# A change to a kernel

A Trainium2 kernel in Tile for eight cores. Each change is traced through the code before it is run; then its result is given, and at the end why.

## The inputs

From the reference program:

~~~python
kernel_name = 'mk_macaron_d1_jaxref_r8_0dc3fc'
~~~

The reference program's inputs, by name, type and shape, before any split over the cores:

~~~text
L0_attn_hidden_states: bfloat16 [16, 256, 128]
L0_attn_Wq: bfloat16 [128, 128]
L0_attn_Wk: bfloat16 [128, 128]
L0_attn_Wv: bfloat16 [128, 128]
L0_attn_Wo: bfloat16 [128, 128]
L0_ffn_gate_w: bfloat16 [8, 128]
L0_ffn_expert_bias: bfloat16 [8]
L0_ffn_w1: bfloat16 [8, 128, 352]
L0_ffn_w2: bfloat16 [8, 352, 128]
L0_ffn_w3: bfloat16 [8, 128, 352]
~~~

## The kernel

This version passes the check below.

~~~python
import numpy as np
import concourse.tile as tile
import concourse.bass as bass
from concourse import mybir
from concourse.masks import make_identity
from concourse.libnrt import PhysicalAddress, logical_to_physical_core_id
from concourse.kernels.custom_comms.operand import get_peer_info
BF = mybir.dt.bfloat16
F32 = mybir.dt.float32
I32 = mybir.dt.int32
ACTF = mybir.ActivationFunctionType
ALU = mybir.AluOpType
AX = mybir.AxisListType
ET = mybir.EngineType
NE, D, HID = 8, 128, 352
KC = (128, 128, 96)
EPS = 1e-5
LIMIT = 255.0 * 2 ** 16
LNEXP = "natural_log_exp_and_others"
def input_shard_spec():
    return {"L0_attn_hidden_states": (("core_a", "core_b", "hbm"), None, None)}
def constants():
    t = np.zeros((128, 39), np.float32)
    for p in range(128):
        t[p, (p % 32) // 8] = 1.0
        t[p, 4:12] = np.arange(8) - 100
        t[p, 12:20] = 8.0 ** np.arange(8)
        t[p, 20] = p if p < 8 else 0
        for e in range(8):
            t[p, 21 + e] = 1.0 if p < e else (-100.0 if p == e else 0.0)
        t[p, 29] = 1.0
        t[p, 38] = -LIMIT
        if p < 8:
            t[p, 30 + p] = p
    return t
def drive(main, side, every=1):
    for _ in main:
        for _ in range(every):
            next(side, None)
    for _ in side:
        pass
def kernel(tc, ins, outs):
    nc = tc.nc
    x_d = ins["L0_attn_hidden_states"]
    out = outs[0]
    V, S, G, T = nc.vector, nc.scalar, nc.gpsimd, nc.tensor
    tab_d = nc.inline_tensor(constants(), name="ctab")
    with tc.sbuf_pool(name="const", bufs=1) as cp, tc.sbuf_pool(name="work", bufs=1) as wp, \
            tc.psum_pool(name="ps", bufs=1, reuse_waits="tile") as pp_, \
            tc.manual_schedule(engines={ET.PE, ET.DVE, ET.Activation}):
        nbufs = {"S": 4, "a": 1, "m": 1, "o": 1, "y": 1}
        turn = [0]
        def bank(shape, dt, tags):
            turn[0] += 1
            tag = tags[turn[0] % len(tags)]
            return pp_.tile(shape, dt, name="ps_" + tag, tag=tag, bufs=nbufs[tag])
        S.preload_act_table_set(LNEXP)
        xb = cp.tile([128, 4, D], BF, name="xb")
        nc.sync.dma_start(out=xb[:].rearrange("p (b c) d -> p b c d", b=2),
                          in_=x_d.rearrange("b (p c) d -> p b c d", c=2))
        gate = cp.tile([8, D], BF, name="gate")
        nc.scalar.dma_start(out=gate[:], in_=ins["L0_ffn_gate_w"][:, :])
        tab = cp.tile([128, 39], F32, name="tab")
        nc.scalar.dma_start(out=tab[:], in_=tab_d[:, :])
        bias = cp.tile([128, NE], BF, name="bias")
        nc.scalar.dma_start(out=bias[:], in_=ins["L0_ffn_expert_bias"].rearrange("(o e) -> o e", o=1).to_broadcast([128, NE]))
        w1 = cp.tile([128, NE, HID], BF, name="w1")
        w3 = cp.tile([128, NE, HID], BF, name="w3")
        w2 = cp.tile([128, NE, 3, D], BF, name="w2")
        for lo, hi_ in ((0, 4), (4, 8)):
            for t, nm in ((w1, "L0_ffn_w1"), (w3, "L0_ffn_w3")):
                nc.sync.dma_start(out=t[:, lo:hi_, :], in_=ins[nm][lo:hi_, :, :].rearrange("e d h -> d e h"))
            nc.sync.dma_start(out=w2[:, lo:hi_, 0:2, :],
                              in_=ins["L0_ffn_w2"][lo:hi_, 0:256, :].rearrange("e (p k) d -> p e k d", k=2))
            nc.sync.dma_start(out=w2[0:96, lo:hi_, 2, :],
                              in_=ins["L0_ffn_w2"][lo:hi_, 256:352, :].rearrange("e p d -> p e d"))
        wqkvo = cp.tile([128, 4, D], BF, name="wqkvo")
        for i, nm in enumerate(("Wq", "Wk", "Wv", "Wo")):
            nc.sync.dma_start(out=wqkvo[:, i, :], in_=ins["L0_attn_" + nm][:, :])
        ident = cp.tile([128, 128], BF, name="ident")
        make_identity(nc, ident[:])
        epst = cp.tile([128, 1], F32, name="epst")
        G.memset(epst[:], EPS)
        cb = cp.tile([128, 39], BF, name="cb")
        G.tensor_copy(cb[:], tab[:])
        hmask = tab[:, 0:4]
        iota = tab[:, 4:12]
        pow8 = tab[:, 12:20]
        ecol = cb[:, 20:21]
        tri = cb[:, 21:29]
        ones = cb[:, 29:30]
        ediag = cb[:, 30:38]
        huge = cb[:, 38:39]
        zero = cp.tile([128, 512], BF, name="zero")
        G.memset(zero[:], 0.0)
        mhalf = cp.tile([128, 2], F32, name="mhalf")
        G.memset(mhalf[:], -0.5)
        Pm = cp.tile([128, 8], BF, name="Pm")
        us = cp.tile([128, 1], BF, name="us")
        w8 = cp.tile([128, 1], BF, name="w8")
        sT = cp.tile([128, 512], BF, name="sT")
        for t in (Pm, us, w8, sT):
            G.memset(t[:], 0.0)
        vaug = [cp.tile([128, 2, 16, 9], BF, name="vaug%d" % b) for b in range(2)]
        for b in range(2):
            G.memset(vaug[b][:, :, :, 8:9], 1.0)
        gT = cp.tile([128, 2, NE], BF, name="gT")
        gW = cp.tile([128, 2, NE], BF, name="gW")
        x1T = [wp.tile([128, 512], BF, name="x1T%d" % b) for b in range(2)]
        wT = cp.tile([128, 4, D], BF, name="wT")
        hiT = wp.tile([128, 512], BF, name="hiT")
        hb = [wp.tile([128, 512], BF, name="hb%d" % k) for k in range(3)]
        xs = [wp.tile([128, 512], BF, name="xs%d" % i) for i in range(2)]
        ez = wp.tile([128, 4, NE], F32, name="ez")
        mk = wp.tile([128, 4, NE], BF, name="mk")
        wgt = wp.tile([128, 4, NE], BF, name="wgt")
        x1 = [wp.tile([128, 2, D], F32, name="x1_%d" % b) for b in range(2)]
        x2 = [wp.tile([128, 2, D], F32, name="x2_%d" % b) for b in range(2)]
        kT = [wp.tile([128, 256], BF, name="kT%d" % b) for b in range(2)]
        qm = [wp.tile([128, 4, 256], BF, name="qm%d" % b) for b in range(2)]
        mine = [wp.tile([128, 2, D], BF, name="mine%d" % b) for b in range(2)]
        every = [wp.tile([128, 8, 256], BF, name="every%d" % b) for b in range(2)]
        for b in range(2):
            G.memset(every[b][:], 0.0)
        ofin = [None, None]
        unsafe = [None, None]
        idle_bank = [None]
        def warm(n):
            for _ in range(n if idle_bank[0] is not None else 0):
                T.matmul(idle_bank[0][:], lhsT=ident[:], rhs=zero[:], start=True, stop=True, skip_group_check=True)
        def copy(eng):
            return S.copy if eng is S else eng.tensor_copy
        def rsqrt_act(var, n, tag):
            r = wp.tile([128, n], F32, name="rstd", tag=tag + "rs")
            S.activation(r[:], var, ACTF.Ln, bias=epst[:])
            S.activation(r[:], r[:], ACTF.Exp, scale=-0.5)
            return r
        def rsqrt_pool(var, tag):
            r = wp.tile([128, 2], F32, name="rstd", tag=tag + "rs")
            G.tensor_scalar(r[:], var, EPS, None, op0=ALU.add)
            G.tensor_tensor(r[:], r[:], mhalf[:], op=ALU.pow)
            return r
        def ln_stats(x, n, tag):
            st = wp.tile([128, n, 6], F32, name="st", tag=tag + "st")
            mv = wp.tile([128, n, 2], F32, name="mv", tag=tag + "mv")
            for c in range(n):
                V.bn_stats(st[:, c, :], x[:, c, :])
            for c in range(n):
                V.bn_aggr(mv[:, c, :], st[:, c, :])
            return mv
        def gate_prep(tags):
            gs = cp.tile([8, 1], F32, name="gs")
            V.tensor_reduce(gs[:], gate[:], axis=AX.X, op=ALU.add)
            V.tensor_scalar(gs[:], gs[:], 1.0 / D, None, op0=ALU.mult)
            gh = cp.tile([8, 2, D], BF, name="gh")
            V.tensor_scalar(gh[:, 0, :], gate[:], gs[:], None, op0=ALU.subtract)
            V.scalar_tensor_tensor(gh[:, 1, :], gate[:], gs[:], gh[:, 0, :], op0=ALU.subtract, op1=ALU.subtract)
            pg = bank([128, 2, NE], BF, tags)
            for i in range(2):
                T.transpose(pg[:, i, :], gh[:, i, :], ident[0:8, 0:8])
            V.tensor_copy(gT[:], pg[:])
        def bc(t, n):
            return t.unsqueeze(2).to_broadcast([128, n, NE])
        def transposes(srcs, dst, tags, ev):
            pt = bank([128, len(srcs) * 128], BF, tags)
            for i, s in enumerate(srcs):
                T.transpose(pt[:, i * 128:(i + 1) * 128], s, ident[:])
            warm(2)
            copy(ev)(dst, pt[:])
        def select(rstd, c0, n, key):
            cs = slice(c0, c0 + n)
            sm = wp.tile([128, n], F32, name="sm", tag=key + "sm")
            V.tensor_reduce(sm[:], ez[:, cs, :], axis=AX.X, op=ALU.add)
            sel = wp.tile([128, n, NE], F32, name="sel", tag=key + "sel")
            for c in range(n):
                V.scalar_tensor_tensor(sel[:, c, :], bias[:], sm[:, c:c + 1], ez[:, c0 + c, :], op0=ALU.mult, op1=ALU.add)
            top = wp.tile([128, n, 8], F32, name="top", tag=key + "top")
            for c in range(n):
                V.max(top[:, c, :], sel[:, c, :])
            V.tensor_tensor(mk[:, cs, :], sel[:], top[:, :, 1:2].to_broadcast([128, n, NE]), op=ALU.is_ge)
            rr = wp.tile([128, n], F32, name="rr", tag=key + "rr")
            V.reciprocal(rr[:], sm[:])
            V.tensor_tensor(rr[:], rr[:], rstd[:], op=ALU.mult)
            return rr
        def weigh(rr, c0, n):
            for c in range(n):
                V.scalar_tensor_tensor(wgt[:, c0 + c, :], ez[:, c0 + c, :], rr[:, c:c + 1], mk[:, c0 + c, :],
                                       op0=ALU.mult, op1=ALU.mult)
        def listing(rr, c0, n, key, tags, ev, res):
            pc = bank([8, 1], F32, tags)
            for c in range(4):
                T.matmul(pc[:], lhsT=mk[:, c, :], rhs=ones, start=c == 0, stop=c == 3)
            warm(1)
            V.tensor_scalar(us[0:8, :], pc[:], 0.5, None, op0=ALU.is_gt)
            weigh(rr, c0, n)
            px = bank([8, 1], F32, tags)
            T.matmul(px[:], lhsT=tri, rhs=us[:], start=True, stop=True)
            ps = bank([8, 512], BF, tags)
            for c in range(4):
                T.transpose(ps[:, c * 128:(c + 1) * 128], wgt[:, c, :], ident[:])
            warm(1)
            junk = wp.tile([8, 8], F32, name="junk", tag=key + "junk")
            with nc.allow_low_precision(reason="powers of eight"):
                V.scalar_tensor_tensor(junk[:], iota[0:8, :], px[:], pow8[0:8, :],
                                       op0=ALU.is_equal, op1=ALU.mult, accum_out=w8[0:8, :])
            V.tensor_scalar(Pm[0:8, :], iota[0:8, :], px[:], None, op0=ALU.is_equal)
            copy(ev)(sT[0:8, :], ps[:])
            pl = bank([1, 65], F32, tags)
            for b in range(2 if unsafe[0] is not None else 0):
                T.matmul(pl[:, 32 * b + 1:32 * b + 33], lhsT=huge, rhs=unsafe[b][:], start=b == 0, stop=True,
                         skip_group_check=True)
            T.matmul(pl[:, 0:1], lhsT=w8[:], rhs=ecol, start=unsafe[0] is None, stop=True, skip_group_check=True)
            warm(1)
            li = wp.tile([1, 1], I32, name="li", tag=key + "li")
            if unsafe[0] is None:
                V.tensor_copy(li[:], pl[:, 0:1])
            else:
                V.tensor_reduce(li[:], pl[:], axis=AX.X, op=ALU.max)
            res.append(li)
        def first_router(res, tags):
            xT = wp.tile([128, 512], BF, name="xT")
            transposes([xb[:, c, :] for c in range(4)], xT[:], tags, S)
            mv = ln_stats(xb, 4, "r1")
            gate_prep(tags)
            rstd = rsqrt_act(mv[:, :, 1], 4, "r1")
            lg = bank([128, 4, NE], F32, tags)
            for c in range(4):
                for j in range(2):
                    T.matmul(lg[:, c, :], lhsT=xT[:, c * 128:(c + 1) * 128], rhs=gT[:, j, :], start=j == 0, stop=j == 1)
            warm(4)
            m = wp.tile([128, 4], F32, name="m", tag="r1m")
            V.tensor_reduce(m[:], lg[:], axis=AX.X, op=ALU.max)
            z = wp.tile([128, 4, NE], F32, name="z", tag="r1z")
            V.tensor_tensor(z[:], lg[:], bc(m[:], 4), op=ALU.subtract)
            V.tensor_tensor(z[:], z[:], bc(rstd[:], 4), op=ALU.mult)
            hi = wp.tile([128, 4, D], BF, name="hi", tag="r1hi")
            for c in range(4):
                V.tensor_scalar(hi[:, c, :], xb[:, c, :], mv[:, c, 0:1], None, op0=ALU.subtract)
            S.activation(ez[:], z[:], ACTF.Exp)
            S.preload_act_table(ACTF.Silu)
            transposes([hi[:, c, :] for c in range(4)], hiT[:], tags, S)
            listing(select(rstd, 0, 4, "r1"), 0, 4, "r1", tags, S, res)
        def gate_parts(b, tags):
            xh = wp.tile([128, 2, D], BF, name="xh", tag="xh", bufs=2)
            xl = wp.tile([128, 2, D], BF, name="xl", tag="xl", bufs=2)
            G.tensor_copy(xh[:], x1[b][:])
            G.tensor_tensor(xl[:], x1[b][:], xh[:], op=ALU.subtract)
            yield
            transposes([xh[:, 0, :], xh[:, 1, :], xl[:, 0, :], xl[:, 1, :]], x1T[b][:], tags, V)
        def gate_through_wo(tags):
            pg = bank([128, NE], F32, tags)
            for j in range(2):
                T.matmul(pg[:], lhsT=wqkvo[:, 3, :], rhs=gT[:, j, :], start=j == 0, stop=j == 1)
            V.tensor_copy(gW[:, 0, :], pg[:])
            V.tensor_tensor(gW[:, 1, :], pg[:], gW[:, 0, :], op=ALU.subtract)
        def second(b, tags, ev, res, then_silu, guard=True):
            key = "s%d" % b
            o = ofin[b]
            rl = wp.tile([128, 2, 16, 1], F32, name="rl", tag="rl", bufs=2)
            V.reciprocal(rl[:], o[:, :, :, 8:9])
            if guard:
                cl = wp.tile([128, 2, 16, 1], F32, name="cl", tag="cl")
                G.tensor_scalar(cl[:], rl[:], 1e-30, 1e20, op0=ALU.max, op1=ALU.min)
                G.tensor_tensor(cl[:], cl[:], rl[:], op=ALU.subtract)
                unsafe[b] = wp.tile([128, 32], BF, name="unsafe%d" % b)
                G.tensor_scalar(unsafe[b][:], cl[:].rearrange("p a h d -> p (a h d)"), 0.0, 1.0, op0=ALU.is_equal, op1=ALU.subtract)
            ao = wp.tile([128, 2, 16, 8], BF, name="ao", tag="ao", bufs=2)
            V.tensor_tensor(ao[:].rearrange("p a h d -> p (a h) d"), o[:].rearrange("p a h d -> p (a h) d")[:, :, 0:8],
                            rl[:].rearrange("p a h d -> p (a h) d").to_broadcast([128, 32, 8]), op=ALU.mult)
            yield
            aoT = wp.tile([128, 256], BF, name="aoT", tag="aoT", bufs=2)
            transposes([ao[:, sc, :, :].rearrange("p h d -> p (h d)") for sc in range(2)], aoT[:], tags, ev)
            yield
            py = bank([128, 2, D], F32, tags)
            for sc in range(2):
                T.matmul(py[:, sc, :], lhsT=aoT[:, sc * 128:(sc + 1) * 128], rhs=wT[:, 3, :], start=True, stop=True)
            lg = bank([128, 2, NE], F32, ["y" if guard else "S"])
            for c in range(2):
                xh, xl, at = (t[:, o_ + c * 128:o_ + (c + 1) * 128] for t, o_ in ((x1T[b], 0), (x1T[b], 256), (aoT, 0)))
                terms = [(xh, gT, 0), (xh, gT, 1), (xl, gT, 0), (at, gW, 0), (at, gW, 1)]
                for i, (l, g, j) in enumerate(terms):
                    T.matmul(lg[:, c, :], lhsT=l, rhs=g[:, j, :], start=i == 0, stop=i == 4)
            warm(4)
            V.tensor_tensor(x2[b][:], py[:], x1[b][:], op=ALU.add)
            mv = ln_stats(x2[b], 2, key)
            yield
            rstd = rsqrt_pool(mv[:, :, 1], key) if guard and not then_silu else rsqrt_act(mv[:, :, 1], 2, key)
            m = wp.tile([128, 2], F32, name="m", tag=key + "m")
            V.tensor_reduce(m[:], lg[:], axis=AX.X, op=ALU.max)
            z = wp.tile([128, 2, NE], F32, name="z", tag=key + "z")
            V.tensor_tensor(z[:], lg[:], bc(m[:], 2), op=ALU.subtract)
            hi = wp.tile([128, 2, D], BF, name="hi", tag=key + "hi")
            if then_silu:
                V.tensor_tensor(z[:], z[:], bc(rstd[:], 2), op=ALU.mult)
            for c in range(2):
                V.tensor_scalar(hi[:, c, :], x2[b][:, c, :], mv[:, c, 0:1], None, op0=ALU.subtract)
            if not then_silu:
                yield
                V.tensor_tensor(z[:], z[:], bc(rstd[:], 2), op=ALU.mult)
                yield
            S.activation(ez[:, 2 * b:2 * b + 2, :], z[:], ACTF.Exp)
            if then_silu:
                S.preload_act_table(ACTF.Silu)
            pt = bank([128, 256], BF, tags)
            for c in range(2):
                T.transpose(pt[:, c * 128:(c + 1) * 128], hi[:, c, :], ident[:])
            warm(4)
            yield
            rr = select(rstd, 2 * b, 2, key)
            if then_silu:
                copy(ev)(hiT[:, b * 256:(b + 1) * 256], pt[:])
                listing(rr, 2, 2, key, tags, S, res)
            else:
                yield
                copy(ev)(hiT[:, b * 256:(b + 1) * 256], pt[:])
                weigh(rr, 0, 2)
        why = "expert numbers and their count, made on chip from one-hot rows"
        def ffn(li, tags, yout, otherwise=None):
            pick = Pm if li is not None else ident
            def scaled(i):
                sb = bank([128, 512], F32, tags)
                T.matmul(sb[:], lhsT=pick[:, i:i + 1].to_broadcast([128, 128]), rhs=sT[:], start=True, stop=True)
                if i:
                    sc = wp.tile([128, 512], BF, name="sc", tag="sc", bufs=2)
                    S.copy(sc[:], sb[:])
                    return sc
                return sb
            def scale(i, sb):
                V.tensor_tensor(xs[i % 2][:], hiT[:], sb[:], op=ALU.mult)
            scale(0, scaled(0))
            if li is not None:
                W = nc.values_load(li[0:1, 0:1], engines=[ET.PE, ET.DVE, ET.Activation], min_val=0, max_val=2 ** 31 - 1,
                                   skip_runtime_bounds_check_because=why)
                ids = [(W >> (3 * i)) & 7 for i in range(8)]
                yout.append(bank([128, 4, D], F32, ["y"]))
            else:
                ids = list(range(8))
            y = yout[0]
            def mm2(e, k, first):
                M = KC[k]
                for c in range(4):
                    T.matmul(y[:, c, :], lhsT=hb[k][0:M, c * 128:(c + 1) * 128],
                             rhs=w2[0:M, bass.ds(e, 1), k, :].rearrange("p o d -> p (o d)"),
                             start=first and k == 0 and c == 0, stop=True, skip_group_check=True)
            def block(i):
                sb = None
                for k in range(3):
                    M = KC[k]
                    pair = tuple(bank([128, 512], F32, tags) for _ in range(2))
                    for dst, w in zip(pair, (w1, w3)):
                        wk = w[:, bass.ds(ids[i], 1), k:256:2] if k < 2 else w[:, bass.ds(ids[i], 1), 256:352]
                        T.matmul(dst[0:M, :], lhsT=wk.rearrange("p o d -> p (o d)"), rhs=xs[i % 2][:], start=True, stop=True)
                    sl = wp.tile([128, 512], BF, name="sl", tag="sl", bufs=3)
                    S.activation(sl[0:M, :], pair[0][0:M, :], ACTF.Silu)
                    if k == 0 and i < 7:
                        sb = scaled(i + 1)
                    if i > 0:
                        mm2(ids[i - 1], k, i == 1)
                    if k == 1 and i < 7:
                        scale(i + 1, sb)
                    V.tensor_tensor(hb[k][0:M, :], sl[0:M, :], pair[1][0:M, :], op=ALU.mult)
                    yield
            def deep(i):
                with tc.If(W > 8 ** i - 1, preferred_fallthrough_block=False) as c:
                    for _ in block(i):
                        pass
                    if i < 7:
                        deep(i + 1)
                    else:
                        for k in range(3):
                            mm2(ids[7], k, False)
                        if otherwise is not None:
                            with tc.If(W > int(LIMIT) - 1, preferred_fallthrough_block=False):
                                otherwise()
                with c.Else():
                    for k in range(3):
                        mm2(ids[i - 1], k, False)
            yield
            yield from block(0)
            yield from block(1)
            yield from block(2)
            if li is not None:
                deep(3)
            else:
                for i in range(3, 8):
                    yield from block(i)
                for k in range(3):
                    mm2(7, k, False)
        def prep(b, y, tags, idle):
            V.scalar_tensor_tensor(x1[b][:], y[:, 2 * b:2 * b + 2, :], 0.5, xb[:, 2 * b:2 * b + 2, :], op0=ALU.mult, op1=ALU.add)
            mv = ln_stats(x1[b], 2, "at%d" % b)
            yield
            rstd = rsqrt_act(mv[:, :, 1], 2, "at%d" % b) if idle else rsqrt_pool(mv[:, :, 1], "at%d" % b)
            yield
            xn = wp.tile([128, 2, D], BF, name="xn", tag="xn", bufs=2)
            for c in range(2):
                V.tensor_scalar(xn[:, c, :], x1[b][:, c, :], mv[:, c, 0:1], rstd[:, c:c + 1], op0=ALU.subtract, op1=ALU.mult)
            yield
            xnT = wp.tile([128, 256], BF, name="xnT", tag="xnT", bufs=2)
            transposes([xn[:, 0, :], xn[:, 1, :]], xnT[:], tags, S if idle else V)
            yield
            pq = bank([128, 256], F32, tags)
            pk = bank([128, 256], F32, tags)
            T.matmul(pq[:], lhsT=wT[:, 0, :], rhs=xnT[:], start=True, stop=True)
            T.matmul(pk[:], lhsT=wT[:, 1, :], rhs=xnT[:], start=True, stop=True)
            qT = wp.tile([128, 256], BF, name="qT", tag="qT", bufs=2)
            V.tensor_copy(qT[:], pq[:])
            copy(S if idle else V)(kT[b][:], pk[:])
            if not idle:
                yield
            for j in range(4):
                V.tensor_scalar(qm[b][:, j, :], qT[:], hmask[:, j:j + 1], None, op0=ALU.mult)
            yield
            pv = bank([128, 2, D], F32, tags)
            for c in range(2):
                T.matmul(pv[:, c, :], lhsT=xnT[:, c * 128:(c + 1) * 128], rhs=wT[:, 2, :], start=True, stop=True)
            V.tensor_copy(vaug[b][:, :, :, 0:8], pv[:].rearrange("p c (h d) -> p c h d", d=8))
        def attn():
            tiles = [(b, n, tci, gi) for b in range(2) for n in range(4) for tci in range(2) for gi in range(2)]
            sps, pts = {}, {}
            def score(t):
                b, n, tci, gi = tiles[t]
                g = n % 2 * 2 + gi
                r = slice(32 * g, 32 * g + 32)
                sps[t] = bank([128, 2, 256], F32, ["S"])
                T.matmul(sps[t][:], lhsT=kT[b][r, tci * 128: tci * 128 + 128],
                         rhs=qm[b][r, n // 2 * 2:n // 2 * 2 + 2, :], start=True, stop=True)
            def pv(b, n, q):
                gi, jj = q // 2, q % 2
                h = 4 * (n % 2 * 2 + gi) + 2 * (n // 2) + jj
                first = n == 0 and q == 0
                if first:
                    ofin[b] = bank([128, 2, 16, 9], F32, ["o"])
                o = ofin[b]
                for sc in range(2):
                    for tci in range(2):
                        T.matmul(o[:, sc, h, :], lhsT=pts[b, n, tci, gi][:, jj, sc * 128:(sc + 1) * 128],
                                 rhs=vaug[b][:, tci, h, :], start=first and sc == 0 and tci == 0,
                                 stop=tci == 1, skip_group_check=True)
            for t in range(4):
                score(t)
            yield
            for t in range(32):
                b, n, tci, gi = tiles[t]
                pe = wp.tile([128, 2, 256], BF, name="pe", tag="pe", bufs=12)
                S.activation(pe[:], sps[t][:], ACTF.Exp, scale=float(1 / np.sqrt(8)))
                pts[tiles[t]] = pe
                if t % 2:
                    for u in (t + 3, t + 4):
                        if u < 32:
                            score(u)
                    if t % 16 >= 4:
                        for u in (t - 5, t - 4):
                            pv(u // 16, u % 16 // 4, u % 4)
                if t == 15 or t == 31:
                    for u in range(t - 3, t + 1):
                        pv(b, 3, u % 4)
                yield
        def attn_with_max(b):
            ofin[b] = o = bank([128, 2, 16, 9], F32, ["o"])
            first = True
            for g in range(4):
                r = slice(32 * g, 32 * g + 32)
                for j in range(4):
                    for sc in range(2):
                        ss = slice(sc * 128, sc * 128 + 128)
                        s_ = bank([128, 256], F32, ["S"])
                        T.matmul(s_[:], lhsT=qm[b][r, j, ss], rhs=kT[b][r, :], start=True, stop=True)
                        top = wp.tile([128, 1], F32, name="rowmax", tag="rowmax", bufs=2)
                        V.tensor_reduce(top[:], s_[:], axis=AX.X, op=ALU.max)
                        V.tensor_scalar(top[:], top[:], -float(1 / np.sqrt(8)), None, op0=ALU.mult)
                        p_ = wp.tile([128, 256], BF, name="prow", tag="prow", bufs=2)
                        S.activation(p_[:], s_[:], ACTF.Exp, scale=float(1 / np.sqrt(8)), bias=top[:])
                        pT = wp.tile([128, 256], BF, name="pT", tag="pT", bufs=2)
                        transposes([p_[:, 0:128], p_[:, 128:256]], pT[:], ["m", "a"], V)
                        for tci in range(2):
                            T.matmul(o[:, sc, 4 * g + j, :], lhsT=pT[:, tci * 128:(tci + 1) * 128],
                                     rhs=vaug[b][:, tci, 4 * g + j, :], start=first, stop=tci == 1,
                                     skip_group_check=True)
                            first = False
        def chain(*gens):
            for g in gens:
                yield from g
        def step(g, n=1):
            for _ in range(n):
                next(g, None)
        wide = ["S", "S", "S", "S", "a", "m", "o"]
        busy = ["m", "a"]
        r1 = []
        idle_bank[0] = bank([128, 512], F32, ["y"])
        warm(2)
        first_router(r1, ["m", "o", "S"])
        idle_bank[0] = None
        ys = []
        f0 = ffn(r1[0], wide, ys)
        step(f0, 7)
        pw = bank([128, 512], BF, ["o"])
        for i in range(4):
            T.transpose(pw[:, i * 128:(i + 1) * 128], wqkvo[:, i, :], ident[:])
        S.copy(wT[:], pw[:])
        gate_through_wo(["m"])
        step(f0, 99)
        S.preload_act_table_set(LNEXP)
        at = attn()
        p0 = prep(0, ys[0], ["m", "o", "a"], True)
        p1 = chain(prep(1, ys[0], busy, False), gate_parts(1, busy))
        g0 = gate_parts(0, busy)
        r2 = []
        step(p0, 3)
        step(p1)
        step(p0, 2)
        step(at)
        s0 = second(0, busy, V, r2, False)
        side = {0: [p0, p1, g0], 1: [p1], 3: [p1], 5: [p1], 6: [p1], 8: [g0], 10: [p1], 11: [p1], 13: [p1],
                17: [s0], 19: [s0], 21: [s0], 22: [s0], 24: [s0], 27: [s0], 28: [s0], 30: [s0]}
        for t in range(32):
            for g in side.get(t, ()):
                step(g)
            step(at)
        ys, ys2 = [], []
        step(at, 99)
        step(s0, 99)
        idle_bank[0] = bank([128, 512], F32, ["S"])
        warm(2)
        s1 = second(1, ["m", "o", "a"], V, r2, True)
        step(s1, 99)
        idle_bank[0] = None
        def from_attention():
            S.preload_act_table_set(LNEXP)
            for b in range(2):
                attn_with_max(b)
                for _ in second(b, ["m", "a"], V, [], b == 1, False):
                    pass
            for _ in ffn(None, wide, ys2):
                pass
        f1 = ffn(r2[0], wide, ys2, from_attention)
        step(f1, 99)
        for b in range(2):
            V.scalar_tensor_tensor(mine[b][:], ys2[0][:, 2 * b:2 * b + 2, :], 0.5, x2[b][:], op0=ALU.mult, op1=ALU.add)
        ov = out.rearrange("(r b) (p c) d -> b r p c d", b=2, c=2)
        for b in range(2):
            (nc.sync, S)[b].dma_start(out=ov[b, 0], in_=mine[b][:])
        with tc.collective(replica_groups=[list(range(8))], shared_outs=[e[:] for e in every], sems=2) as cc:
            for arm in tc.SwitchCoreId([ET.Pool]):
                me = arm.logical % 8
                first = arm.logical - me
                chip = [PhysicalAddress.from_phys(logical_to_physical_core_id(first + r, arm.node_id_4),
                                                  node_id=arm.node_id_4) for r in range(8)]
                to = get_peer_info(chip[me], chip[0])
                for b in range(2 if me else 0):
                    cc.remote_dma(every[b][:, me, :], mine[b][:].rearrange("p c d -> p (c d)"), remote_sem=cc.sems[b],
                                  pid=chip[0].pnc, routing_id=chip[0].rid, dma_engine_mask=to.peer_dma_mask)
                if me == 0:
                    cc.wait_entry_barrier(synchronizes=[])
                    n = sum(bin(get_peer_info(c, chip[0]).peer_dma_mask).count("1") for c in chip[1:])
                    for b in range(2):
                        cc.wait_inc(cc.sems[b], n, acquire=[every[b][:]])
        for b in range(2):
            ev_ = every[b][:].rearrange("p r (c d) -> p r c d", c=2)
            for h, eng in enumerate((nc.sync, S)):
                lo, hi_ = ((1, 4), (4, 8))[h]
                eng.dma_start(out=ov[b, lo:hi_].rearrange("r p c d -> p r (c d)"),
                              in_=ev_[:, lo:hi_].rearrange("p r c d -> p r (c d)"))
~~~

## The check

Each version is built for the chip and then run in the instruction-level simulator with its race detector on. The run must end, and the outputs must be finite and agree with the reference within bounds. A version can fail by a data race, a semaphore race, a deadlock, NaN or inf, wrong values, a read of memory that it has not written, or a refusal by the build. The simulator fills memory that was never written with NaN and refuses most reads of bytes that still belong to an earlier tile. Tile gives a tile its slot at its first write; tiles of one tag take their slots in the order in which the code first writes them, while other ready work may be reordered; a deadlock over slots is found when the kernel is built.

## Change 1, to the kernel above

~~~diff
--- before.py
+++ after.py
@@ -107,6 +107,7 @@
         gT = cp.tile([128, 2, NE], BF, name="gT")
         gW = cp.tile([128, 2, NE], BF, name="gW")
         x1T = [wp.tile([128, 512], BF, name="x1T%d" % b) for b in range(2)]
+        wo = cp.tile([128, D], BF, name="wo")
         wT = cp.tile([128, 4, D], BF, name="wT")
         hiT = wp.tile([128, 512], BF, name="hiT")
         hb = [wp.tile([128, 512], BF, name="hb%d" % k) for k in range(3)]
@@ -127,7 +128,7 @@
         idle_bank = [None]
         def warm(n):
             for _ in range(n if idle_bank[0] is not None else 0):
-                T.matmul(idle_bank[0][:], lhsT=ident[:], rhs=zero[:], start=True, stop=True, skip_group_check=True)
+                T.matmul(idle_bank[0][:, 0:128], lhsT=ident[:], rhs=zero[:, 0:128], start=True, stop=True, skip_group_check=True)
         def copy(eng):
             return S.copy if eng is S else eng.tensor_copy
         def rsqrt_act(var, n, tag):
@@ -140,77 +141,86 @@
             G.tensor_scalar(r[:], var, EPS, None, op0=ALU.add)
             G.tensor_tensor(r[:], r[:], mhalf[:], op=ALU.pow)
             return r
-        def ln_stats(x, n, tag):
+        def ln_stats(x, n, tag, between=None):
             st = wp.tile([128, n, 6], F32, name="st", tag=tag + "st")
             mv = wp.tile([128, n, 2], F32, name="mv", tag=tag + "mv")
             for c in range(n):
                 V.bn_stats(st[:, c, :], x[:, c, :])
+            if between is not None:
+                between()
             for c in range(n):
                 V.bn_aggr(mv[:, c, :], st[:, c, :])
             return mv
-        def gate_prep(tags):
+        def gate_mean():
             gs = cp.tile([8, 1], F32, name="gs")
-            V.tensor_reduce(gs[:], gate[:], axis=AX.X, op=ALU.add)
-            V.tensor_scalar(gs[:], gs[:], 1.0 / D, None, op0=ALU.mult)
+            gj = cp.tile([8, D], F32, name="gj")
+            S.activation(gj[:], gate[:], ACTF.Identity, scale=1.0 / D, accum_out=gs[:])
+            return gs
+        def gate_prep(gs, tags):
             gh = cp.tile([8, 2, D], BF, name="gh")
             V.tensor_scalar(gh[:, 0, :], gate[:], gs[:], None, op0=ALU.subtract)
             V.scalar_tensor_tensor(gh[:, 1, :], gate[:], gs[:], gh[:, 0, :], op0=ALU.subtract, op1=ALU.subtract)
             pg = bank([128, 2, NE], BF, tags)
             for i in range(2):
                 T.transpose(pg[:, i, :], gh[:, i, :], ident[0:8, 0:8])
-            V.tensor_copy(gT[:], pg[:])
+            return pg
         def bc(t, n):
             return t.unsqueeze(2).to_broadcast([128, n, NE])
         def transposes(srcs, dst, tags, ev):
             pt = bank([128, len(srcs) * 128], BF, tags)
             for i, s in enumerate(srcs):
                 T.transpose(pt[:, i * 128:(i + 1) * 128], s, ident[:])
-            warm(2)
+            warm(3)
             copy(ev)(dst, pt[:])
         def select(rstd, c0, n, key):
             cs = slice(c0, c0 + n)
             sm = wp.tile([128, n], F32, name="sm", tag=key + "sm")
             V.tensor_reduce(sm[:], ez[:, cs, :], axis=AX.X, op=ALU.add)
             sel = wp.tile([128, n, NE], F32, name="sel", tag=key + "sel")
+            rr = wp.tile([128, n], F32, name="rr", tag=key + "rr")
+            V.reciprocal(rr[:], sm[:])
             for c in range(n):
                 V.scalar_tensor_tensor(sel[:, c, :], bias[:], sm[:, c:c + 1], ez[:, c0 + c, :], op0=ALU.mult, op1=ALU.add)
             top = wp.tile([128, n, 8], F32, name="top", tag=key + "top")
             for c in range(n):
                 V.max(top[:, c, :], sel[:, c, :])
             V.tensor_tensor(mk[:, cs, :], sel[:], top[:, :, 1:2].to_broadcast([128, n, NE]), op=ALU.is_ge)
-            rr = wp.tile([128, n], F32, name="rr", tag=key + "rr")
-            V.reciprocal(rr[:], sm[:])
             V.tensor_tensor(rr[:], rr[:], rstd[:], op=ALU.mult)
             return rr
         def weigh(rr, c0, n):
             for c in range(n):
                 V.scalar_tensor_tensor(wgt[:, c0 + c, :], ez[:, c0 + c, :], rr[:, c:c + 1], mk[:, c0 + c, :],
                                        op0=ALU.mult, op1=ALU.mult)
-        def listing(rr, c0, n, key, tags, ev, res):
+        def weights_out(c0, tags, ev):
+            ps = bank([8, 256], BF, tags)
+            for c in range(2):
+                T.transpose(ps[:, c * 128:(c + 1) * 128], wgt[:, c0 + c, :], ident[:])
+            copy(ev)(sT[0:8, c0 * 128:c0 * 128 + 256], ps[:])
+        def listing(rr, c0, n, key, tags, ev, res, after=None):
             pc = bank([8, 1], F32, tags)
             for c in range(4):
                 T.matmul(pc[:], lhsT=mk[:, c, :], rhs=ones, start=c == 0, stop=c == 3)
-            warm(1)
+            warm(2)
+            weigh(rr, c0, n)
             V.tensor_scalar(us[0:8, :], pc[:], 0.5, None, op0=ALU.is_gt)
-            weigh(rr, c0, n)
+            for c in range(c0, 4, 2):
+                weights_out(c, ["S"], ev)
             px = bank([8, 1], F32, tags)
             T.matmul(px[:], lhsT=tri, rhs=us[:], start=True, stop=True)
-            ps = bank([8, 512], BF, tags)
-            for c in range(4):
-                T.transpose(ps[:, c * 128:(c + 1) * 128], wgt[:, c, :], ident[:])
-            warm(1)
+            warm(2)
             junk = wp.tile([8, 8], F32, name="junk", tag=key + "junk")
             with nc.allow_low_precision(reason="powers of eight"):
                 V.scalar_tensor_tensor(junk[:], iota[0:8, :], px[:], pow8[0:8, :],
                                        op0=ALU.is_equal, op1=ALU.mult, accum_out=w8[0:8, :])
             V.tensor_scalar(Pm[0:8, :], iota[0:8, :], px[:], None, op0=ALU.is_equal)
-            copy(ev)(sT[0:8, :], ps[:])
+            if after is not None:
+                after()
             pl = bank([1, 65], F32, tags)
             for b in range(2 if unsafe[0] is not None else 0):
                 T.matmul(pl[:, 32 * b + 1:32 * b + 33], lhsT=huge, rhs=unsafe[b][:], start=b == 0, stop=True,
                          skip_group_check=True)
             T.matmul(pl[:, 0:1], lhsT=w8[:], rhs=ecol, start=unsafe[0] is None, stop=True, skip_group_check=True)
-            warm(1)
+            warm(2)
             li = wp.tile([1, 1], I32, name="li", tag=key + "li")
             if unsafe[0] is None:
                 V.tensor_copy(li[:], pl[:, 0:1])
@@ -218,28 +228,35 @@
                 V.tensor_reduce(li[:], pl[:], axis=AX.X, op=ALU.max)
             res.append(li)
         def first_router(res, tags):
+            gs = gate_mean()
             xT = wp.tile([128, 512], BF, name="xT")
             transposes([xb[:, c, :] for c in range(4)], xT[:], tags, S)
-            mv = ln_stats(xb, 4, "r1")
-            gate_prep(tags)
+            pgs = []
+            mv = ln_stats(xb, 4, "r1", lambda: pgs.append(gate_prep(gs, tags)))
+            V.tensor_copy(gT[:], pgs[0][:])
             rstd = rsqrt_act(mv[:, :, 1], 4, "r1")
+            warm(4)
             lg = bank([128, 4, NE], F32, tags)
             for c in range(4):
                 for j in range(2):
                     T.matmul(lg[:, c, :], lhsT=xT[:, c * 128:(c + 1) * 128], rhs=gT[:, j, :], start=j == 0, stop=j == 1)
-            warm(4)
+            warm(14)
             m = wp.tile([128, 4], F32, name="m", tag="r1m")
             V.tensor_reduce(m[:], lg[:], axis=AX.X, op=ALU.max)
             z = wp.tile([128, 4, NE], F32, name="z", tag="r1z")
             V.tensor_tensor(z[:], lg[:], bc(m[:], 4), op=ALU.subtract)
             V.tensor_tensor(z[:], z[:], bc(rstd[:], 4), op=ALU.mult)
-            hi = wp.tile([128, 4, D], BF, name="hi", tag="r1hi")
-            for c in range(4):
-                V.tensor_scalar(hi[:, c, :], xb[:, c, :], mv[:, c, 0:1], None, op0=ALU.subtract)
             S.activation(ez[:], z[:], ACTF.Exp)
             S.preload_act_table(ACTF.Silu)
-            transposes([hi[:, c, :] for c in range(4)], hiT[:], tags, S)
-            listing(select(rstd, 0, 4, "r1"), 0, 4, "r1", tags, S, res)
+            hi = wp.tile([128, 4, D], BF, name="hi", tag="r1hi")
+            def centre(cs):
+                for c in cs:
+                    V.tensor_scalar(hi[:, c, :], xb[:, c, :], mv[:, c, 0:1], None, op0=ALU.subtract)
+            centre((0, 1))
+            rr = select(rstd, 0, 4, "r1")
+            centre((2, 3))
+            listing(rr, 0, 4, "r1", tags, S, res,
+                    lambda: transposes([hi[:, c, :] for c in range(4)], hiT[:], tags, S))
         def gate_parts(b, tags):
             xh = wp.tile([128, 2, D], BF, name="xh", tag="xh", bufs=2)
             xl = wp.tile([128, 2, D], BF, name="xl", tag="xl", bufs=2)
@@ -247,26 +264,33 @@
             G.tensor_tensor(xl[:], x1[b][:], xh[:], op=ALU.subtract)
             yield
             transposes([xh[:, 0, :], xh[:, 1, :], xl[:, 0, :], xl[:, 1, :]], x1T[b][:], tags, V)
+        def reorder_wo():
+            for n in range(4):
+                c = 64 * (n % 2) + 16 * (n // 2)
+                G.tensor_copy(wo[:, 32 * n:32 * n + 32].rearrange("p (g c) -> p g c", g=2),
+                              wqkvo[:, 3, c:c + 64].rearrange("p (g c) -> p g c", g=2)[:, :, 0:16] if c + 64 <= D else
+                              wqkvo[:, 3, 64:128].rearrange("p (g c) -> p g c", g=2)[:, :, 16:32])
         def gate_through_wo(tags):
             pg = bank([128, NE], F32, tags)
             for j in range(2):
-                T.matmul(pg[:], lhsT=wqkvo[:, 3, :], rhs=gT[:, j, :], start=j == 0, stop=j == 1)
+                T.matmul(pg[:], lhsT=wo[:], rhs=gT[:, j, :], start=j == 0, stop=j == 1)
             V.tensor_copy(gW[:, 0, :], pg[:])
             V.tensor_tensor(gW[:, 1, :], pg[:], gW[:, 0, :], op=ALU.subtract)
         def second(b, tags, ev, res, then_silu, guard=True):
             key = "s%d" % b
             o = ofin[b]
             rl = wp.tile([128, 2, 16, 1], F32, name="rl", tag="rl", bufs=2)
-            V.reciprocal(rl[:], o[:, :, :, 8:9])
+            ao = wp.tile([128, 2, 16, 8], BF, name="ao", tag="ao", bufs=2)
+            for hs in (slice(0, 12), slice(12, 16)):
+                V.reciprocal(rl[:, :, hs, :], o[:, :, hs, 8:9])
+                w_ = hs.stop - hs.start
+                V.tensor_tensor(ao[:, :, hs, :], o[:, :, hs, 0:8], rl[:, :, hs, :].to_broadcast([128, 2, w_, 8]), op=ALU.mult)
             if guard:
                 cl = wp.tile([128, 2, 16, 1], F32, name="cl", tag="cl")
                 G.tensor_scalar(cl[:], rl[:], 1e-30, 1e20, op0=ALU.max, op1=ALU.min)
                 G.tensor_tensor(cl[:], cl[:], rl[:], op=ALU.subtract)
                 unsafe[b] = wp.tile([128, 32], BF, name="unsafe%d" % b)
                 G.tensor_scalar(unsafe[b][:], cl[:].rearrange("p a h d -> p (a h d)"), 0.0, 1.0, op0=ALU.is_equal, op1=ALU.subtract)
-            ao = wp.tile([128, 2, 16, 8], BF, name="ao", tag="ao", bufs=2)
-            V.tensor_tensor(ao[:].rearrange("p a h d -> p (a h) d"), o[:].rearrange("p a h d -> p (a h) d")[:, :, 0:8],
-                            rl[:].rearrange("p a h d -> p (a h) d").to_broadcast([128, 32, 8]), op=ALU.mult)
             yield
             aoT = wp.tile([128, 256], BF, name="aoT", tag="aoT", bufs=2)
             transposes([ao[:, sc, :, :].rearrange("p h d -> p (h d)") for sc in range(2)], aoT[:], tags, ev)
@@ -280,7 +304,7 @@
                 terms = [(xh, gT, 0), (xh, gT, 1), (xl, gT, 0), (at, gW, 0), (at, gW, 1)]
                 for i, (l, g, j) in enumerate(terms):
                     T.matmul(lg[:, c, :], lhsT=l, rhs=g[:, j, :], start=i == 0, stop=i == 4)
-            warm(4)
+            warm(15)
             V.tensor_tensor(x2[b][:], py[:], x1[b][:], op=ALU.add)
             mv = ln_stats(x2[b], 2, key)
             yield
@@ -301,19 +325,20 @@
             S.activation(ez[:, 2 * b:2 * b + 2, :], z[:], ACTF.Exp)
             if then_silu:
                 S.preload_act_table(ACTF.Silu)
-            pt = bank([128, 256], BF, tags)
+            pt = bank([128, 256], BF, ["S"] if then_silu else tags)
             for c in range(2):
                 T.transpose(pt[:, c * 128:(c + 1) * 128], hi[:, c, :], ident[:])
-            warm(4)
+            warm(6)
             yield
             rr = select(rstd, 2 * b, 2, key)
             if then_silu:
-                copy(ev)(hiT[:, b * 256:(b + 1) * 256], pt[:])
-                listing(rr, 2, 2, key, tags, S, res)
+                listing(rr, 2, 2, key, tags, S, res, lambda: copy(ev)(hiT[:, b * 256:(b + 1) * 256], pt[:]))
             else:
                 yield
                 copy(ev)(hiT[:, b * 256:(b + 1) * 256], pt[:])
                 weigh(rr, 0, 2)
+                yield
+                weights_out(0, tags, V)
         why = "expert numbers and their count, made on chip from one-hot rows"
         def ffn(li, tags, yout, otherwise=None):
             pick = Pm if li is not None else ident
@@ -325,8 +350,10 @@
                     S.copy(sc[:], sb[:])
                     return sc
                 return sb
+            halves = (slice(0, 256), slice(256, 512))
             def scale(i, sb):
-                V.tensor_tensor(xs[i % 2][:], hiT[:], sb[:], op=ALU.mult)
+                for r in (halves if i == 0 else (slice(0, 512),)):
+                    V.tensor_tensor(xs[i % 2][:, r], hiT[:, r], sb[:, r], op=ALU.mult)
             scale(0, scaled(0))
             if li is not None:
                 W = nc.values_load(li[0:1, 0:1], engines=[ET.PE, ET.DVE, ET.Activation], min_val=0, max_val=2 ** 31 - 1,
@@ -347,9 +374,10 @@
                 for k in range(3):
                     M = KC[k]
                     pair = tuple(bank([128, 512], F32, tags) for _ in range(2))
-                    for dst, w in zip(pair, (w1, w3)):
-                        wk = w[:, bass.ds(ids[i], 1), k:256:2] if k < 2 else w[:, bass.ds(ids[i], 1), 256:352]
-                        T.matmul(dst[0:M, :], lhsT=wk.rearrange("p o d -> p (o d)"), rhs=xs[i % 2][:], start=True, stop=True)
+                    for r in (halves if i == k == 0 else (slice(0, 512),)):
+                        for dst, w in zip(pair, (w1, w3)):
+                            wk = w[:, bass.ds(ids[i], 1), k:256:2] if k < 2 else w[:, bass.ds(ids[i], 1), 256:352]
+                            T.matmul(dst[0:M, r], lhsT=wk.rearrange("p o d -> p (o d)"), rhs=xs[i % 2][:, r], start=True, stop=True)
                     sl = wp.tile([128, 512], BF, name="sl", tag="sl", bufs=3)
                     S.activation(sl[0:M, :], pair[0][0:M, :], ACTF.Silu)
                     if k == 0 and i < 7:
@@ -434,7 +462,7 @@
                 o = ofin[b]
                 for sc in range(2):
                     for tci in range(2):
-                        T.matmul(o[:, sc, h, :], lhsT=pts[b, n, tci, gi][:, jj, sc * 128:(sc + 1) * 128],
+                        T.matmul(o[:, sc, 4 * n + q, :], lhsT=pts[b, n, tci, gi][:, jj, sc * 128:(sc + 1) * 128],
                                  rhs=vaug[b][:, tci, h, :], start=first and sc == 0 and tci == 0,
                                  stop=tci == 1, skip_group_check=True)
             for t in range(4):
@@ -473,8 +501,9 @@
                         S.activation(p_[:], s_[:], ACTF.Exp, scale=float(1 / np.sqrt(8)), bias=top[:])
                         pT = wp.tile([128, 256], BF, name="pT", tag="pT", bufs=2)
                         transposes([p_[:, 0:128], p_[:, 128:256]], pT[:], ["m", "a"], V)
+                        at_ = 8 * (j // 2) + 4 * (g // 2) + 2 * (g % 2) + j % 2
                         for tci in range(2):
-                            T.matmul(o[:, sc, 4 * g + j, :], lhsT=pT[:, tci * 128:(tci + 1) * 128],
+                            T.matmul(o[:, sc, at_, :], lhsT=pT[:, tci * 128:(tci + 1) * 128],
                                      rhs=vaug[b][:, tci, 4 * g + j, :], start=first, stop=tci == 1,
                                      skip_group_check=True)
                             first = False
@@ -488,15 +517,16 @@
         busy = ["m", "a"]
         r1 = []
         idle_bank[0] = bank([128, 512], F32, ["y"])
-        warm(2)
+        warm(8)
         first_router(r1, ["m", "o", "S"])
         idle_bank[0] = None
         ys = []
         f0 = ffn(r1[0], wide, ys)
         step(f0, 7)
+        reorder_wo()
         pw = bank([128, 512], BF, ["o"])
         for i in range(4):
-            T.transpose(pw[:, i * 128:(i + 1) * 128], wqkvo[:, i, :], ident[:])
+            T.transpose(pw[:, i * 128:(i + 1) * 128], wqkvo[:, i, :] if i < 3 else wo[:], ident[:])
         S.copy(wT[:], pw[:])
         gate_through_wo(["m"])
         step(f0, 99)
@@ -512,7 +542,7 @@
         step(at)
         s0 = second(0, busy, V, r2, False)
         side = {0: [p0, p1, g0], 1: [p1], 3: [p1], 5: [p1], 6: [p1], 8: [g0], 10: [p1], 11: [p1], 13: [p1],
-                17: [s0], 19: [s0], 21: [s0], 22: [s0], 24: [s0], 27: [s0], 28: [s0], 30: [s0]}
+                17: [s0], 19: [s0], 21: [s0], 22: [s0], 24: [s0], 26: [s0], 27: [s0], 29: [s0], 31: [s0]}
         for t in range(32):
             for g in side.get(t, ()):
                 step(g)
@@ -521,7 +551,7 @@
         step(at, 99)
         step(s0, 99)
         idle_bank[0] = bank([128, 512], F32, ["S"])
-        warm(2)
+        warm(4)
         s1 = second(1, ["m", "o", "a"], V, r2, True)
         step(s1, 99)
         idle_bank[0] = None
~~~

### Trace

1. Hunks in order.
 - `wo`: new SBUF tile [128,128] bf16.
 - `warm`: writes columns 0:128 of the idle bank.
 - `ln_stats`: takes a `between` callback.
 - `gate_mean`: the ScalarE accumulator gives `gs`; new `gj` [8,128] fp32.
 - `gate_prep`: returns `pg`.
 - `select`: reciprocal moved up.
 - `weights_out`: replaces the 512-wide `ps` by [8,256] banks.
 - `listing`: new order and an `after` callback.
 - `first_router`: reordered.
 - `reorder_wo`, `gate_through_wo`: permuted columns.
 - `second`: reciprocal and product in two head ranges, `pt` on tag "S", one more yield.
 - `ffn`: first scale and first matmuls in halves.
 - `pv` and `attn_with_max`: head positions in `o`.
 - `side`: nine entries for `s0`; warm counts.

2. Head order. `pv` has q = 2gi+jj, h = 8(n%2)+4gi+2(n//2)+jj, and now writes slot 4n+q while still reading `vaug[b][:, tci, h, :]`. Slot columns 32n+8q+d must therefore meet `Wo` columns 64(n%2)+32gi+16(n//2)+8jj+d.
 - n=0: c=0, groups at 0 and 32, 16 wide: 0..15, 32..47. Expected.
 - n=1: c=64, 64+64=128, not over D: 64..79, 96..111. Expected.
 - n=2: c=16: 16..31, 48..63. Expected.
 - n=3: c=80, 144 > 128, so the else branch takes 64:128 with 16:32: 80..95 and 112..127. Expected 80 and 112.

 The destination is 32 columns split 2 by 16, so the shapes agree and all 128 columns of `wo` are written.

3. Does every consumer use the new order? `wT[:, 3, :]` is the transpose of `wo[:]` by the conditional in the `pw` loop, and `gW` comes from `lhsT=wo[:]`. Both are contracted only with `aoT`. In the fallback g = 2(n%2)+gi and j = 2(n//2)+jj, so 4n+2gi+jj = 8(j//2)+4(g//2)+2(g%2)+j%2, which is exactly `at_`. For g=3, j=3 it is 8+4+2+1=15; for g=1, j=2 it is 8+0+2+0=10, and `pv` with n=2, gi=1, jj=0 gives 10 too. The order is consistent on both paths.

4. Accumulation bits in `o`. The only start is still at n=0, q=0, sc=0, tci=0. By the Trainium skill's PSUM page, later matmuls without it overwrite where bits are clear and add where set. Each slot gets tci=0 and then tci=1 once, and slots 0..15 are all visited, so the permutation leaves this sound.

5. `wo` ordering. `reorder_wo` is Pool work on SBUF only. It is called after `step(f0, 7)` (one initial yield plus six of blocks 0 and 1), outside any `If`, and ahead of the PE reads of `wo`. The tracked write-read dependency covers it, and each partition stays on its own core.

6. `gs`. `S.activation(gj[:], gate[:], ACTF.Identity, scale=1.0 / D, accum_out=gs[:])` sums fp32 results over 128 columns, replacing sum times 1/128, a power of two. Could the table lack Identity? The ScalarE page says identity sits in every set as filler. Does the accumulator need clearing first? The skill describes adding results along the free dimension into the accumulator and does not say who resets it. This is the only ScalarE accumulation in the printed kernel, so nothing earlier here could leave a residue. `gs` is read by VectorE only afterwards, inside `between`.

7. Split head ranges in `second`. The slices 0:12 and 12:16 cover all 16; `rl` and `ao` are fully written before Pool reads `rl` and the PE reads `ao`. The operands are [128,2,12,8] and [128,2,4,8]: three free dimensions, with `rl` broadcast by step 0. The DVE page's three 3-D patterns for tensor_tensor hold them. Only `o` is in PSUM. Could VectorE read the bank while PE still writes it? For b=0 the read is at t=17, after the t=15 `pv` calls; for b=1 it follows `step(at, 99)`; Tile's same-bank tracking orders both.

8. `weights_out` coverage. First router: `range(0, 4, 2)` gives 0 and 2, columns 0:256 and 256:512 of `sT`. Second router: `s0` calls it with 0 and `listing` with c0=2. Yields of `s0`: formerly seven and eight steps; now eight yields and nine steps. The new `side` has 17, 19, 21, 22, 24, 26, 27, 29, 31: nine. `weigh(rr, 0, 2)` comes a step before the transposes. In the fallback b=0 likewise fills 0:256. Rows 8 and up of `sT` keep the zero memset.

9. Tag rotation in the first router, turn after the idle bank being 1: xT 2 "S", pg 3 "m", lg 4 "o", pc 5 "S", ps 6 and 7 "S", px 8 "S", hiT 9 "m", pl 10 "o". Five tiles on four S slots: px reuses xT's, whose reader is an earlier ScalarE copy. hiT follows pg, read by the `gT` copy; pl follows lg, read by `m` and `z`. No cycle.

10. Does the shifted turn hurt `f0`? It starts at 11: scaled(0) "a", y at 12, block 0: o, S, S, S, S, a, m; block 1 the same. Then pw "o" at 27 and pg "m" at 28, whose predecessors were read within block 1. Block 2 starts at 29: S, S, S, a, m, o, S. At most three of these banks live at once, adjacent in the rotation, so none needs a slot held by its own later reader. Phase does not matter.

11. Banks elsewhere. In `s1`, idle, pt and ps take three of four S slots, with the score tiles already read. On m/o/a, pc takes py's slot after the `x2` add, and pl takes pc's after `us`. In `s0`, pt is copied before `weights_out` allocates. In the fallback on m/a, px takes pc's slot, and px already needs `us`, the reader of pc. All close.

12. PE/VectorE cross order in `listing`: V runs weigh, us, then junk; PE runs pc, weight transposes, px, after-transposes, pl. Transposes need weigh, px needs us, junk needs px, pl needs junk's `w8`. Acyclic. `centre` fills all four chunks of `hi` before `after` reads them.

13. Halves. `scale(0)` writes xs[0] 0:256, then 256:512; block 0, k=0 issues w1/w3 per half with start=True. The second start clears bits of the bank, not data, and nothing accumulates later, so both halves survive to Silu and the product. Each half of xs is written before its matmul reads it.

14. Space grows by 256 bytes for `wo` and 512 for `gj` per partition: small. `warm` narrows a bank that nobody reads.

15. Weighing: no fault stands. The riskiest new access is the permuted `o` slots against `wo`, closed by the n=3 else branch and `at_`. Residual doubt lies with the ScalarE accumulator and the three-dimensional tensor_tensor. The forecast is that the version passes.

Verdict before the run: it passes the check (chance of passing: 88 in 100).

### Result

The version passed the check.

## Why change 1 passed

A near version deadlocked:

~~~text
concourse.bass_interp.DeadlockException: Deadlock detected!
Tile ps_m_1238 (needed by I-1239, InstMatmult from kernel.py::209) is waiting for a slot of tag 'm' of pool 'ps' (bufs=1); all of that tag's slots are held by ps_m_1203.
If the tiles on a line above must be live at the same time, raise bufs= for their tag or give some of them another tag.
Core 0, ins I-1240, InstMatmult from kernel.py::131 deadlocked waiting for instruction I-1239, InstMatmult from kernel.py::209 to start in instruction I-1240
Core 0, ins I-1241, InstMatmult from kernel.py::131 deadlocked waiting for instruction I-1240, InstMatmult from kernel.py::131 to start in instruction I-1241
[cut]
~~~

From that version to this one:

~~~diff
--- before.py
+++ after.py
@@ -326,5 +326,5 @@
             if then_silu:
                 S.preload_act_table(ACTF.Silu)
-            pt = bank([128, 256], BF, tags)
+            pt = bank([128, 256], BF, ["S"] if then_silu else tags)
             for c in range(2):
                 T.transpose(pt[:, c * 128:(c + 1) * 128], hi[:, c, :], ident[:])
~~~

The version passes because nothing in its slot order waits on itself; the place that could most easily have broken is `pt` in `second(1, ["m", "o", "a"], V, r2, True)`. Its copy to `hiT` now runs in `after()`, inside `listing`, behind `junk` and `Pm` on VectorE, and `junk` reads `px`.

`bank` advances `turn` on every call. With aoT's bank at turn t, py is t+1, lg t+2, pt t+3, pc t+4, the weights' `ps` t+5, px t+6 and pl t+7. With three tags, pt and px share a tag. In the near version px therefore needs the one slot that pt holds until the copy, and that copy stands behind `junk`, which needs px: a cycle.

The message names tag 'm', held by `ps_m_1203`. Counted from the hunk headers of change 1, line 209 is px's matmul in `listing` and line 131 the matmul in `warm`, so the waiting tile is px, followed by its `warm(2)`. The first router's px is on "S" and the fallback does not warm, so this is `second(1, ...)`, where the tile before px on its tag is pt.

`["S"] if then_silu else tags` moves pt to a tag of four slots. The turn still advances, so px finds aoT's slot, already copied out, and the cycle is gone. In the kernel before the change pt stood on `tags` too, but `copy(ev)(hiT...)` came before `listing`. The rule comes from the code's `bufs=1` tags and the message.

On a chip. No chip run of this version is shown, and a pass in the simulator leaves that open.

The trace in hindsight. The forecast was right. Step 11 decided it: pt on "S" beside idle and `ps`, pc after py, pl after pc, each recounted as correct. It left out the one tile that matters in `s1`: px, at t+6, takes aoT's slot at t. Step 12's order on PE and VectorE is correct but counts data waits only, and step 15 names the head order as the riskiest place, where the near run shows pt's tag to be. Step 6 left open who resets the ScalarE accumulator; the pass shows only that the checker accepts the one accumulation made here and the 3-D `tensor_tensor` of step 7.

To carry over. When a PSUM tile's read is moved later, past other tiles drawn from the same rotating one-slot tags, count the turns to see whether one of those tiles lands on its tag and whether the moved read waits, through its engine's order, on that tile.
